# A change to a kernel

A Trainium2 kernel in raw Bass. Each change is traced through the code before it is run; then its result is given, and at the end why.

## The inputs

From the reference program:

~~~python
kernel_name = 'mk_gps_d1_gnn_r32_7ec29e'
~~~

The reference program's inputs, by name, type and shape:

~~~text
x: float32 [3125, 256]
src: int32 [50000]
dst: int32 [50000]
L0_gnn_W_self: float32 [256, 256]
L0_gnn_W_neigh: float32 [256, 256]
L0_mix_kln_weight: float32 [8, 1, 32]
L0_mix_kln_bias: float32 [8, 1, 32]
L0_mix_vln_weight: float32 [8, 1, 32]
L0_mix_vln_bias: float32 [8, 1, 32]
L0_ffn_gate_w: float32 [256, 16]
L0_ffn_gate_b: float32 [16]
L0_ffn_w1: float32 [16, 256, 512]
L0_ffn_w2: float32 [16, 256, 512]
L0_ffn_w3: float32 [16, 512, 256]
~~~

## The kernel

This version passes the check below. Parts that the changes do not touch are left out, as marked.

~~~python
from contextlib import ExitStack
import concourse.bass as bass
from concourse import mybir
F32 = mybir.dt.float32
F16 = mybir.dt.float16
I32 = mybir.dt.int32
U32 = mybir.dt.uint32
ALU = mybir.AluOpType
ACT = mybir.ActivationFunctionType
AX = mybir.AxisListType.X
ds = bass.ds
P = 128
# ... lines 13 to 16 left out
WSCALE = 32.0
def build(nc, x, src, dst, w_self, w_neigh, kln_w, kln_b, vln_w, vln_b,
          gate_w, gate_b, w1, w2, w3, out):
    N, D = x.shape
    TP = 125
    NT = N // TP
    BT = 5
    NB = NT // BT
# ... lines 25 to 30 stand in the diff
    HK = HID // P
    MAXT = 64
    RING = 4
    WPIECE = KC * HID
    WROW = 6 * WPIECE
    assert NT * TP == N and NG * GC * TP == NEDGE and (2 * N + NE * (P - 1)) // P <= MAXT
    hs_dram = nc.dram_tensor("h_sparse_pairs", (N, 2 * D), F16, kind="Internal").ap()
    y_dram = nc.dram_tensor("y_pairs", (N, 2 * D), F16, kind="Internal").ap()
    w_dram = nc.dram_tensor("expert_weight_pairs", (NE, P, WROW), F16, kind="Internal").ap()
    o_dram = nc.dram_tensor("expert_rows", (2 * N + MAXT * P, D), F32, kind="Internal").ap()
    with ExitStack() as ctx:
        def sb(name, shape, dt):
            return ctx.enter_context(nc.sbuf_tensor(name, shape, dt))
        def sem(name):
            return ctx.enter_context(nc.semaphore(name))
        x_sb = sb("x_sb", [TP, NT, D], F32)
        XN, ACC = NT * D, NT * (D + 1)
        arena = sb("arena", [P, XN + ACC], F32)
        xn = arena[0:TP, 0:XN].rearrange("p (t d) -> p t d", t=NT)
        acc = arena[0:TP, XN:XN + ACC].rearrange("p (t d) -> p t d", t=NT)
        wring = arena[:, 0:RING * WROW // 2].bitcast(F16)
        obuf = arena[0:TP, 0:2 * BT * 2 * D].rearrange("p (b t d) -> p b t d", b=2, t=BT)
        wn = sb("wn", [P, KC, D], F32)
        wmix = sb("wmix", [P, KC, D], F32)
        gw = sb("gw", [P, KC, NE], F32)
        ident = sb("ident", [P, P], F32)
        ident16 = sb("ident16", [P, P], F16)
        earlier = sb("earlier", [P, P], F32)
        earlier16 = sb("earlier16", [P, P], F16)
        ones = sb("ones", [P, P], F32)
        ones16 = sb("ones16", [P, P], F16)
        zeros = sb("zeros", [1, 512], F32)
        headmask = sb("headmask", [P, P], F32)
        iota = sb("iota", [TP, N], F32)
        thr = sb("thr", [P, NT - 1], F32)
        iota_tok = sb("iota_tok", [TP, NT, 2], F32)
        iota_slot = sb("iota_slot", [P, MAXT], F32)
        upto = sb("upto", [TP, NE, NE], F32)
        rows = sb("rows", [1, 2 * D + NE], F32)
# ... lines 70 to 87 stand in the diff
        mv = sb("mv", [TP, BT, 2], F32)
        ve = sb("ve", [TP, BT], F32)
        sd = sb("sd", [TP, BT], F32)
        rc = sb("rc", [TP, BT], F32)
        max8 = sb("max8", [TP, BT, 8], F32)
        zc = sb("zc", [TP, NH, HC], F32)
        sq = sb("sq", [TP, NH, HC], F32)
        z = sb("z", [TP, KC, P + 1], F32)
        hm = sb("hm", [TP, NH], F32)
        hv = sb("hv", [TP, NH], F32)
        hsd = sb("hsd", [TP, NH], F32)
        hr = sb("hr", [TP, NH], F32)
        kv1 = sb("kv1", [P, P], F32)
        kv2 = sb("kv2", [P, P], F32)
        xst = sb("xst", [TP, D], F32)
# ... lines 103 to 108 stand in the diff
        pick = sb("pick", [TP, NT, 2], F32)
        gap = sb("gap", [TP, NT], F32)
        wk = sb("wk", [TP, NT, 2], F32)
        ohe = sb("ohe", [TP, 2, NT, NE], F32)
        mask16 = sb("mask16", [TP, NT, NE], F16)
# ... lines 114 to 118 left out
        ends = sb("ends", [TP, NE], F32)
        starts = sb("starts", [TP, NE], F32)
        slot = sb("slot", [TP, NT, 2], F32)
        slot_i = sb("slot_i", [TP, NT, 2], I32)
# ... lines 123 to 131 stand in the diff
        tok = sb("tok", [P, MAXT], F32)
        tok_i = sb("tok_i", [P, MAXT], I32)
        tok_s = sb("tok_s", [P, MAXT], I32)
        wslot = sb("wslot", [P, MAXT], F32)
        eot = sb("eot", [1, MAXT], F32)
        ecmp = sb("ecmp", [1, MAXT, NE - 1], F32)
        tab_e = sb("tab_e", [1, MAXT], I32)
        tab_r = sb("tab_r", [1, MAXT], I32)
        tab_end = sb("tab_end", [1, NE + 2], I32)
        now_tok = sb("now_tok", [P, 2], I32)
        now_dst = sb("now_dst", [P, 2], I32)
        xg = sb("xg", [P, 2, 2 * D], F16)
        xT = sb("xT", [P, 2, 2 * KC, P], F16)
        act1 = wl[:, :].rearrange("p (b h) -> p b h", b=2)
        hid = wp[:, :, :].rearrange("p a n -> p (a n)").bitcast(F32).rearrange("p (b h) -> p b h", b=2)
        hT = sb("hT", [P, 2, 2, HID], F16)
        orow = sb("orow", [P, 2, D], F32)
        bank = [ctx.enter_context(nc.psum_tensor(f"bank{i}", [P, 512], F32)) for i in range(8)]
# ... lines 150 to 156 stand in the diff
        ps_pos = bank[4][0:TP, 0:NT * NE].rearrange("p (t e) -> p t e", t=NT)
        ps_cnt = bank[5][0:TP, 0:NE]
        ps_inv = bank[6][:, 0:2 * MAXT].rearrange("p (a s) -> p a s", a=2)
        ps_xT = [bank[0], bank[1]]
        ps_1 = [bank[2], bank[3]]
        ps_2 = [bank[4], bank[5]]
        ps_o = [bank[6], bank[7]]
# ... lines 164 to 170 left out
        s_cnt = sem("s_cnt")
# ... lines 172 to 183 left out
        s_mm = sem("s_mm")
        s_h = sem("s_h")
        s_sparse = sem("s_sparse")
        s_hi = sem("s_hi")
# ... lines 188 to 198 stand in the diff
        s_hsd = sem("s_hsd")
        s_z = sem("s_z")
        s_gram = sem("s_gram")
        s_kv = sem("s_kv")
        s_xst = sem("s_xst")
        s_xsTp = sem("s_xsTp")
# ... lines 205 to 214 stand in the diff
        s_y = sem("s_y")
        s_T2 = sem("s_T2")
        s_T2c = sem("s_T2c")
        s_lg = sem("s_lg")
# ... lines 219 to 249 left out
        def rows_of(dram, i):
            return dram.rearrange("(b t p) d -> b p t d", t=BT, p=TP)[i]
        def rows_dyn(dram, i):
            return dram.rearrange("(b t p) d -> p b t d", t=BT, p=TP)[:, ds(i, 1), :, :].rearrange(
# ... lines 254 to 266 stand in the diff
            sp.dma_start(e_i[:, 0, :], src.rearrange("(g e) -> g e", g=NG)).then_inc(s_edges, 16)
            sp.dma_start(e_i[:, 1, :], dst.rearrange("(g e) -> g e", g=NG)).then_inc(s_edges, 16)
            for i in range(1, NB):
                sp.wait_ge(s_x, 16 * i)
                sp.dma_start(x_sb[:, BT * i:BT * (i + 1), :], rows_of(x, i)).then_inc(s_x, 16)
            sp.dma_start(wmix[:, :, :], w_self.rearrange("(c p) n -> p c n", p=P)).then_inc(s_small, 16)
# ... lines 273 to 276 left out
            with nc.allow_non_contiguous_dma("512 channel weights"):
                for a, v in enumerate((kln_w, kln_b)):
                    sp.dma_start(kcol[:, a, :], v.rearrange("(c h) a d -> (h a d) c", c=KC)).then_inc(s_small, 16)
# ... lines 280 to 302 stand in the diff
                sp.dma_start(wring[:, e * WROW:(e + 1) * WROW], w_dram[e]).then_inc(s_we, 16)
                sp.wait_ge(s_we, 16 * (e + 1))
            sp.wait_ge(s_etab, 1)
            with nc.sync.Fori(RING, NE) as e:
                done = sp.value_load(tab_end[0:1, ds(e - RING, 1)], min_val=1, max_val=MAXT)
                sp.wait_ge(s_C, done)
                sp.nop(nofuse=True)
                sp.dma_start(wring[:, ds((e % RING) * WROW, WROW)],
                             w_dram[ds(e, 1), :, :].rearrange("a p n -> (a p) n")).then_inc(s_we, 16)
                sp.wait_ge(s_we, 16 * e + 16)
                sp.nop(nofuse=True)
            last_pair = sp.value_load(tab_end[0:1, NE:NE + 1], min_val=NE // 2 - 1, max_val=MAXT // 2 - 1)
# ... lines 315 to 318 left out
            for i in range(NB):
# ... lines 320 to 323 left out
        def _(pool):
            pool.sem_inc(s_lo5, 1)
            pool.sem_inc(s_lo2, 1)
# ... lines 327 to 347 left out
            g.affine_select(out=upto[:, :, :], in_=ones[0:TP, 0:1].unsqueeze(2).to_broadcast([TP, NE, NE]),
# ... lines 349 to 351 left out
            g.affine_select(out=headmask[:, :].rearrange("p (h d) -> p h d", d=HC),
                            in_=headmask[:, :].rearrange("p (h d) -> p h d", d=HC),
                            compare_op=ALU.is_ge, fill=0.0, base=HC - 1, pattern=[[HC, P // HC], [0, HC]],
# ... lines 355 to 357 left out
            def keep_xn(i):
                pool.wait_ge(s_y5, BT * i + BT)
                g.tensor_copy(xn[:, ds(BT * i, BT), :], y5[:, :, :]).then_inc(s_y5copied, 1)
            def low_halves(i, full, ready, signal):
                pool.wait_ge(ready, i + 1)
                g.tensor_tensor(pair5[:, :, 0:D], full[:, :, :], pair5[:, :, D:2 * D], ALU.subtract).then_inc(signal, 1)
            keep_xn(0)
            with g.Fori(0, NB - 1) as i:
                keep_xn(i + 1)
                low_halves(i, hsp5, s_hi, s_lo5)
# ... lines 368 to 375 stand in the diff
                                             bass.IndirectOffsetOnAxis(now_src[:, k:k + 1], 0)).then_inc(s_msg[k], 16)
            with g.Fori(0, NB) as i:
                low_halves(i, y5, s_hi2, s_lo2)
            wide = [TP, 2 * BT, MAXT]
            with g.Fori(0, NB) as i:
                pool.wait_ge(s_ohhi, i + 1)
                g.tensor_tensor(oh_val[:, :, 1, :], oh_hi[:, :, :],
                                wk[:, ds(BT * i, BT), :].rearrange("p t k -> p (t k)").unsqueeze(2).to_broadcast(wide),
                                ALU.mult).then_inc(s_ohw, 1)
            pool.wait_ge(s_etab, 1)
            pool.wait_ge(s_pairs2, 16 * (NB + 1))
# ... lines 387 to 407 left out
        def _(act):
            a = nc.scalar
            act.sem_inc(s_o, 2)
            def roots(i, ready, signal):
                act.wait_ge(ready, i + 1)
                a.activation(sd[:, :], ve[:, :], ACT.Sqrt).then_inc(signal, 1)
            def copy_T(i, k, ready, signal):
                act.wait_ge(ready, BT * i + k + 1)
                a.copy(yT[:, k, :, :], ps_T[k % 2]).then_inc(signal, 1)
            def high_halves(i, full, ready, stored, signal):
                act.wait_ge(ready, i + 1)
                act.wait_ge(stored, 16 * i + 16)
                a.copy(pair5[:, :, D:2 * D], full[:, :, :]).then_inc(signal, 1)
            def copy_h(i, k):
                act.wait_ge(s_mm, BT * i + k + 1)
                a.copy(acc[:, ds(BT * i + k, 1), 0:D].rearrange("p a d -> p (a d)"),
                       ps_h[k % 2][0:TP, 0:D]).then_inc(s_h, 1)
# ... lines 425 to 432 left out
            with a.Fori(0, NB - 1) as i:
                block_1(i + 1)
                high_halves(i, hsp5, s_sparse, s_pairs, s_hi)
            high_halves(NB - 1, hsp5, s_sparse, s_pairs, s_hi)
            for m, t in enumerate((srcT, dstT)):
                for k in range(GC):
                    act.wait_ge(s_eT, GC * (m + 1))
                    a.copy(t[:, :, k], ps_edge[0:TP, 128 * k:128 * k + NG] if m == 0 else
                           bank[3][0:TP, 128 * k:128 * k + NG]).then_inc(s_eTc, 1)
            act.wait_ge(s_eTc, 2 * GC)
            act.wait_ge(s_tabp, 1)
            a.copy(tab[0:1, 0:228], bank[2][0:1, 0:228]).then_inc(s_tab, 1)
            act.wait_ge(s_rowp, 2)
# ... lines 446 to 476 stand in the diff
                    copy_T(i, k, s_T2, s_T2c)
                act.wait_ge(s_pairs2, 16 * i + 16)
                a.copy(pair5[:, :, D:2 * D], y5[:, :, :]).then_inc(s_hi2, 1)
            act.wait_ge(s_gap, NB)
            a.activation(wk[:, :, 1], gap[:, :], ACT.Exp).then_inc(s_exp, 1)
            def index_in(r, b):
                a.copy(now_tok[:, b:b + 1], tok_s[:, ds(2 * r + b, 1)]).then_inc(s_now, 1)
            def silu(r, b):
                j = 2 * r + b
                act.wait_ge(s_h1, j + 1)
                a.activation(act1[:, b, :], ps_1[b][:, :], ACT.Silu, scale=1.0 / WSCALE).then_inc(s_silu, 1)
            def hid_high(r, b):
                act.wait_ge(s_hid, 2 * r + b + 1)
                a.copy(hT[:, b, 0, :], hid[:, b, :]).then_inc(s_hhi, 1)
            def rows_out(r, b, first=False):
                j = 2 * r + b
                if not first:
                    act.wait_ge(s_sc[b], 16 * r)
                a.copy(now_dst[:, b:b + 1], tok_i[:, ds(j, 1)])
                act.wait_ge(s_C, j + 1)
                a.activation(orow[:, b, :], ps_o[b][:, 0:D], ACT.Copy, scale=wslot[:, ds(j, 1)])
# ... lines 498 to 524 left out
            act.wait_ge(s_out, 16 * NB)
        @block.vector
        def _(dve):
            v = nc.vector
            def normalise(i, signal_var, wait_sd, signal_y):
# ... lines 530 to 536 left out
                v.tensor_scalar(ve[:, :], mv[:, :, 1], LN_EPS, None, ALU.add).then_inc(signal_var, 1)
# ... lines 538 to 543 left out
                for k in range(BT):
                    v.tensor_scalar(y5[:, k, :], x_sb[:, ds(BT * i + k, 1), :].rearrange("p a d -> p (a d)"),
                                    mv[:, k, 0:1], rc[:, k:k + 1], ALU.subtract, ALU.mult).then_inc(signal_y, 1)
# ... lines 547 to 553 left out
            def sparse(i):
# ... lines 555 to 558 left out
                for _ in range(TOPK // 8):
                    for k in range(BT):
                        v.max(max8[:, k, :], rep5[:, k, :])
                    dve.drain()
                    for k in range(BT):
                        v.match_replace(rep5[:, k, :], max8[:, k, :], rep5[:, k, :], TAKEN)
                    dve.drain()
                dve.wait_ge(s_lo5, i + 1)
                v.scalar_tensor_tensor(hsp5[:, :, :], rep5[:, :, :], TAKEN, acc[:, ds(BT * i, BT), 0:D],
                                       ALU.is_equal, ALU.mult).then_inc(s_sparse, 1)
# ... lines 569 to 571 left out
            v.tensor_copy(ident16[:, :], ident[:, :])
            v.tensor_copy(ones16[:, :], ones[:, :])
            v.tensor_copy(earlier16[:, :], earlier[:, :]).then_inc(s_consts2, 1)
            dve.wait_ge(s_ef, 1)
            v.tensor_reduce(lohi[:, 0:1], e_f[:, 1, :], AX, ALU.min)
            v.tensor_reduce(lohi[:, 1:2], e_f[:, 1, :], AX, ALU.max)
            dve.drain()
            for a_ in range(2):
                v.tensor_scalar(cmp[:, :], thr[0:NG, :], float(TP), lohi[:, a_:a_ + 1], ALU.mult, ALU.is_le)
# ... lines 581 to 589 stand in the diff
                dve.wait_ge(s_y5copied, i + 1)
                normalise(i + 1, s_var, s_sd, s_y5)
                sparse(i)
# ... lines 593 to 616 stand in the diff
                dve.drain()
                v.tensor_tensor(zc[:, :, :], heads, hm[:, :].unsqueeze(2).to_broadcast([TP, NH, HC]),
                                ALU.subtract).then_inc(s_zc, 1)
            def spread(t):
                dve.wait_ge(s_sq, t + 1)
                v.tensor_reduce(hv[:, :], sq[:, :, :], AX, ALU.add)
                dve.drain()
                v.tensor_scalar(hv[:, :], hv[:, :], 1.0 / (HC - 1), 1e-30, ALU.mult, ALU.max).then_inc(s_hv, 1)
            def scale(t):
                dve.wait_ge(s_hsd, t + 1)
                root_step(hv, hsd, hr)
                v.tensor_scalar(hsd[:, :], hr[:, :], 0.5, MIX_EPS, ALU.mult, ALU.add)
                dve.drain()
                v.reciprocal(hr[:, :], hsd[:, :])
                dve.drain()
                dve.wait_ge(s_gram, t + 1)
                v.tensor_tensor(z[:, :, 0:P].rearrange("p c (h d) -> p c h d", d=HC),
                                zc[:, :, :].rearrange("p (c h) d -> p c h d", c=KC),
                                hr[:, :].rearrange("p (c h) -> p c h", c=KC).unsqueeze(3).to_broadcast(
                                    [TP, KC, NH // KC, HC]), ALU.mult).then_inc(s_z, 1)
            def finish_kv():
                dve.wait_ge(s_gram, NT + 1)
                dve.wait_ge(s_small, 7 * 16)
                dve.wait_ge(s_row, 2)
                for c in range(KC):
                    vw = rowsb[:, c * P:(c + 1) * P]
                    vb = rowsb[:, D + c * P:D + (c + 1) * P]
                    v.tensor_scalar(kv2[:, :], vb, ps_gram[:, c, P:P + 1], None, ALU.mult)
                    v.tensor_tensor(kv1[:, :], ps_gram[:, c, 0:P], vw, ALU.mult)
                    dve.drain()
                    v.tensor_tensor(kv1[:, :], kv1[:, :], kv2[:, :], ALU.add)
                    dve.drain()
                    v.tensor_scalar(kv1[:, :], kv1[:, :], kcol[:, 0, c:c + 1], None, ALU.mult)
                    v.tensor_tensor(kv2[:, :], ps_srow[:, c, :], vw, ALU.mult)
                    dve.drain()
                    v.scalar_tensor_tensor(kv2[:, :], vb, float(N), kv2[:, :], ALU.mult, ALU.add)
                    dve.drain()
                    v.scalar_tensor_tensor(kv1[:, :], kv2[:, :], kcol[:, 1, c:c + 1], kv1[:, :], ALU.mult, ALU.add)
                    dve.drain()
                    v.tensor_tensor(kv1[:, :], kv1[:, :], headmask[:, :], ALU.mult)
                    dve.drain()
                    v.scalar_tensor_tensor(kv1[:, :], kv1[:, :], 1.0 / N, ident[:, :], ALU.mult, ALU.add)
                    dve.drain()
# ... lines 660 to 694 stand in the diff
            v.reciprocal(gap[:, :], rdeg[:, :])
            dve.drain()
            v.tensor_copy(rdeg[:, :], gap[:, :])
            dve.drain()
            dve.wait_ge(s_y5copied, NB)
            with v.Fori(0, NB) as i:
                for k in range(BT):
                    row = x_sb[:, ds(BT * i + k, 1), :].rearrange("p a d -> p (a d)")
                    v.scalar_tensor_tensor(row, acc[:, ds(BT * i + k, 1), 0:D].rearrange("p a d -> p (a d)"),
                                           rdeg[:, ds(BT * i + k, 1)], row, ALU.mult, ALU.add)
# ... lines 705 to 707 left out
                for k in range(BT):
                    dve.wait_ge(s_lg, BT * i + k + 1)
                    v.tensor_tensor(lg5[:, k, :], ps_h[k % 2][0:TP, 0:NE], rowsb[0:TP, 2 * D:], ALU.add).then_inc(s_lgc, 1)
# ... lines 711 to 725 left out
            v.tensor_tensor(mask16[:, :, :], ohe[:, 0, :, :], ohe[:, 1, :, :], ALU.add).then_inc(s_mask, 1)
# ... lines 727 to 766 left out
            with v.Fori(0, NB) as i:
# ... lines 768 to 770 left out
                v.tensor_tensor(oh_hi[:, :, :], iota[:, 0:MAXT].unsqueeze(1).to_broadcast([TP, 2 * BT, MAXT]),
                                spread_out(slot_hi).to_broadcast([TP, 2 * BT, MAXT]), ALU.is_equal).then_inc(s_ohhi, 1)
# ... lines 773 to 790 left out
            dve.wait_ge(s_invp, NB + 1)
# ... lines 792 to 805 left out
            def rows_T(r, b):
                dve.wait_ge(s_xTp, 2 * r + b + 3)
                v.tensor_copy(xT[:, b, :, :], ps_xT[b][:, 0:2 * P].bitcast(F16).rearrange(
                    "p (a m) -> p a m", a=2 * KC)).then_inc(s_xT, 1)
            def gated(r, b):
# ... lines 811 to 813 left out
                v.scalar_tensor_tensor(hid[:, b, :], ps_2[b][:, :], 1.0 / WSCALE, act1[:, b, :], ALU.mult,
                                       ALU.mult).then_inc(s_hid, 1)
            def hid_low(r, b):
                dve.wait_ge(s_hhi, 2 * r + b + 1)
                v.tensor_tensor(hT[:, b, 1, :], hid[:, b, :], hT[:, b, 0, :], ALU.subtract).then_inc(s_hlo, 1)
# ... lines 819 to 824 left out
            with v.Fori(0, last_pair) as r:
# ... lines 826 to 833 left out
            for i in range(NB):
                dve.wait_ge(s_ol[i % 2], 16 * (i // 2 + 1))
                for k in range(2):
                    last = v.tensor_tensor(x_sb[:, BT * i:BT * (i + 1), :], x_sb[:, BT * i:BT * (i + 1), :],
                                           obuf[:, i % 2, :, k * D:(k + 1) * D], ALU.add)
                    if k == 0:
                        dve.drain()
                last.then_inc(s_fin, 1)
# ... lines 842 to 848 stand in the diff
            def turn(i, k, ready, copied):
                pe.wait_ge(ready, BT * i + k + 1)
                for c in range(KC):
                    mm = t_.transpose(ps_T[k % 2][:, c, :], y5[:, k, c * P:(c + 1) * P], ident[0:TP, 0:TP])
                return mm
            def tile_product(i, k, w, width, copied):
                pe.wait_ge(copied, BT * i + k + 1)
                for c in range(KC):
                    mm = t_.matmul(ps_h[k % 2][0:TP, 0:width], yT[:, k, c, :], w[:, c, :],
                                   start=(c == 0), stop=(c == KC - 1))
                return mm
# ... lines 860 to 871 left out
            with t_.Fori(1, NB) as i:
# ... lines 873 to 876 left out
            for m in range(2):
                for k in range(GC):
                    t_.transpose((ps_edge if m == 0 else bank[3])[0:TP, 128 * k:128 * k + NG],
                                 e_f[:, m, k * TP:(k + 1) * TP], ident[0:NG, 0:NG]).then_inc(s_eT, 1)
            pe.wait_ge(s_cnt, 1)
            t_.matmul(bank[2][0:1, 0:128], lohi[:, 3:4], earlier[0:NG, :], start=True, stop=True)
            t_.matmul(bank[2][0:1, 128:228], lohi[:, 2:3], ident[0:NG, 0:NG], start=True, stop=True).then_inc(s_tabp, 1)
            pe.wait_ge(s_small, 7 * 16)
            t_.matmul(bank[0][:, :], ones[0:1, :], rows[:, 0:512], start=True, stop=True).then_inc(s_rowp, 1)
            t_.matmul(bank[1][:, 0:2 * D + NE - 512], ones[0:1, :], rows[:, 512:], start=True, stop=True).then_inc(s_rowp, 1)
            t_.matmul(ps_gram.rearrange("p c m -> p (c m)"), ones[0:1, :], zeros[:, 0:KC * (P + 1)], start=True,
# ... lines 888 to 939 stand in the diff
                block_products(i, s_y, s_T2, s_T2c, gw, NE, s_lg, s_lgc)
            pe.wait_ge(s_mask, 1)
            flat = ps_pos.rearrange("p t e -> p (t e)")
            t_.matmul(flat, earlier16[0:TP, 0:TP], mask16[:, :, :].rearrange("p t e -> p (t e)"), start=True,
                      stop=False, skip_group_check=True)
            for t in range(NT - 1):
                t_.matmul(ps_pos[:, t + 1:NT, :], ones16[0:TP, 0:TP],
                          mask16[:, t:t + 1, :].to_broadcast([TP, NT - 1 - t, NE]), start=False, stop=(t == NT - 2),
                          skip_group_check=True)
            for t in range(NT):
                mm = t_.matmul(ps_cnt, ones16[0:TP, 0:TP], mask16[:, t, :], start=(t == 0), stop=(t == NT - 1))
            mm.then_inc(s_pos, 1)
            t_.matmul(bank[6][:, 0:2 * MAXT], ones[0:1, :], zeros[:, 0:2 * MAXT], start=True, stop=True,
                      skip_group_check=True)
            with t_.Fori(0, NB) as i:
                pe.wait_ge(s_ohv, i + 1)
                pe.wait_ge(s_ohw, i + 1)
                for n in range(2 * BT):
                    mm = t_.matmul(bank[6][:, 0:2 * MAXT], oh_lo[:, n, :],
                                   oh_val[:, n, :, :].rearrange("p a s -> p (a s)"), start=False, stop=True,
                                   skip_group_check=True)
                mm.then_inc(s_invp, 1)
            pe.wait_ge(s_etab, 1)
            def turn_rows(r, b):
                pe.wait_ge(s_xg[b], 16 * r + 16)
                view = ps_xT[b][:, 0:2 * P].bitcast(F16).rearrange("p (a m) -> p a m", a=2 * KC)
                for n in range(2 * KC):
                    mm = t_.transpose(view[:, n, :], xg[:, b, n * P:(n + 1) * P], ident16[:, :])
                mm.then_inc(s_xTp, 1)
            def ring_of(j):
                return pe.value_load(tab_r[0:1, ds(j, 1)], min_val=0, max_val=RING - 1)
            def up(r, b):
# ... lines 972 to 976 left out
                for n, (ps, done) in enumerate(((ps_1[b], s_h1), (ps_2[b], s_h2))):
                    for h in range(HK):
                        first = True
                        for c in range(KC):
                            for wpart, xpart in ((0, 1), (0, 0), (1, 1)):
                                at = (2 * n + wpart) * WPIECE + c * HID + h * P
                                mm = t_.matmul(ps[:, h * P:(h + 1) * P], wring[:, ds(off + at, P)],
                                               xT[:, b, KC * xpart + c, :], start=first,
                                               stop=(c == KC - 1 and wpart == 1))
                                first = False
                    mm.then_inc(done, 1)
            def down(r, b):
# ... lines 989 to 992 left out
                first = True
                for h in range(HK):
                    for hpart, wpart in ((0, 0), (0, 1), (1, 0)):
                        at = (4 + wpart) * WPIECE + h * D
                        mm = t_.matmul(ps_o[b][:, 0:D], hT[:, b, hpart, h * P:(h + 1) * P], wring[:, ds(off + at, D)],
                                       start=first, stop=(h == HK - 1 and hpart == 1))
                        first = False
                mm.then_inc(s_C, 1)
# ... lines 1001 to 1029 left out
    for i, (shape, dtype) in enumerate(_OUTS):
# ... lines 1031 to 1036 left out
~~~

## The check

Each version is built for the chip and then run in the instruction-level simulator with its race detector on. The run must end, and the outputs must be finite and agree with the reference within bounds. A version can fail by a data race, a semaphore race, a deadlock, NaN or inf, wrong values, a read of memory that it has not written, or a refusal by the build. The simulator fills memory that was never written with NaN and refuses most reads of bytes that still belong to an earlier tile.

## Change 1, to the kernel above

~~~diff
--- before.py
+++ after.py
@@ -25,6 +25,7 @@
     KC = D // P
     NEDGE = src.shape[0]
     GC = 4
+    GR = 4
     NG = NEDGE // (GC * TP)
     NH, _, HC = kln_w.shape
     NE, _, HID = w1.shape
@@ -70,18 +71,20 @@
         rowsb = sb("rowsb", [P, 2 * D + NE], F32)
         kcol = sb("kcol", [P, 2, KC], F32)
         e_i = sb("e_i", [NG, 2, GC * TP], I32)
-        rep5 = sb("rep5", [TP, BT, D], F32)
+        rep5_all = sb("rep5", [P, BT * D], F32)
+        rep5 = rep5_all[0:TP, :].rearrange("p (t d) -> p t d", t=BT)
         e_f = sb("e_f", [NG, 2, GC * TP], F32)
         srcT = sb("srcT", [TP, NG, GC], F32)
         dstT = sb("dstT", [TP, NG, GC], F32)
         lohi = sb("lohi", [NG, 4], F32)
         cmp = sb("cmp", [NG, NT - 1], F32)
         tab = sb("tab", [1, 256], I32)
-        now_src = sb("now_src", [TP, 2 * GC], I32)
-        msg = sb("msg", [TP, 2 * GC, 2 * D + 2], F16)
-        oh_dst = sb("oh_dst", [TP, GC, TP], F16)
+        now_src = sb("now_src", [TP, GR * GC], I32)
+        msg = sb("msg", [TP, GR * GC, 2 * D + 2], F16)
+        oh_dst = sb("oh_dst", [TP, 3, GC, TP], F16)
         y5 = sb("y5", [TP, BT, D], F32)
-        hsp5 = sb("hsp5", [TP, BT, D], F32)
+        hsp5_all = sb("hsp5", [P, BT * D], F32)
+        hsp5 = hsp5_all[0:TP, :].rearrange("p (t d) -> p t d", t=BT)
         pair5 = sb("pair5", [TP, BT, 2 * D], F16)
         yT = sb("yT", [P, BT, KC, TP], F32)
         stats = sb("stats", [TP, BT, 6], F32)
@@ -103,6 +106,8 @@
         xsT = sb("xsT", [P, KC, TP], F32)
         wl = sb("wl", [P, WPIECE], F32)
         wp = sb("wp", [P, 2, WPIECE], F16)
+        wl_ring = [wl[:, :], rep5_all[:, 0:WPIECE]]
+        wp_ring = [wp[:, :, :], hsp5_all[:, 0:WPIECE].bitcast(F16).rearrange("p (a n) -> p a n", a=2)]
         rdeg = sb("rdeg", [TP, NT], F32)
         lg5 = sb("lg5", [TP, BT, NE], F32)
         mi5 = sb("mi5", [TP, BT, 8], U32)
@@ -123,9 +128,11 @@
         sl_i = sb("sl_i", [TP, 2, NT, 2], I32)
         slot_hi = sb("slot_hi", [TP, NT, 2], F32)
         slot_lo = sb("slot_lo", [TP, NT, 2], F32)
-        oh_lo = sb("oh_lo", [TP, 2 * BT, P], F32)
-        oh_hi = sb("oh_hi", [TP, 2 * BT, MAXT], F32)
-        oh_val = sb("oh_val", [TP, 2 * BT, 2, MAXT], F32)
+        onehots = msg[:, :, :].rearrange("p k d -> p (k d)").bitcast(F32)
+        oh_lo = onehots[:, 0:2 * BT * P].rearrange("p (n s) -> p n s", n=2 * BT)
+        oh_hi = onehots[:, 2 * BT * P:2 * BT * (P + MAXT)].rearrange("p (n s) -> p n s", n=2 * BT)
+        oh_val = onehots[:, 2 * BT * (P + MAXT):2 * BT * (P + 3 * MAXT)].rearrange(
+            "p (n a s) -> p n a s", n=2 * BT, a=2)
         inv = sb("inv", [P, 2, MAXT], F32)
         free = sb("free", [P, MAXT], F32)
         dest = sb("dest", [P, MAXT], F32)
@@ -150,7 +157,8 @@
         ps_T = [bank[0][:, 0:KC * TP].rearrange("p (c t) -> p c t", c=KC),
                 bank[1][:, 0:KC * TP].rearrange("p (c t) -> p c t", c=KC)]
         ps_h = [bank[2], bank[3]]
-        ps_item = bank[4]
+        ps_first = [bank[1], bank[4]]
+        ps_more = bank[7]
         ps_gram = bank[5][:, 0:KC * (P + 1)].rearrange("p (c m) -> p c m", c=KC)
         ps_srow = bank[6][:, 0:D].rearrange("p (c m) -> p c m", c=KC)
         ps_edge = bank[7]
@@ -188,11 +196,12 @@
         s_lo5 = sem("s_lo5")
         s_pairs = sem("s_pairs")
         s_idx = sem("s_idx")
-        s_msg = [sem(f"s_msg{k}") for k in range(2 * GC)]
+        s_msg = [sem(f"s_msg{k}") for k in range(GR * GC)]
         s_grp = sem("s_grp")
         s_oh = sem("s_oh")
-        s_item = sem("s_item")
-        s_added = sem("s_added")
+        s_first = sem("s_first")
+        s_ohm = sem("s_ohm")
+        s_more = sem("s_more")
         s_zc = sem("s_zc")
         s_sq = sem("s_sq")
         s_hv = sem("s_hv")
@@ -205,10 +214,10 @@
         s_xsT = sem("s_xsT")
         s_mixp = sem("s_mixp")
         s_u = sem("s_u")
-        s_wl = sem("s_wl")
+        s_wl = [sem(f"s_wl{b}") for b in range(2)]
         s_whi = sem("s_whi")
         s_wsplit = sem("s_wsplit")
-        s_wst = sem("s_wst")
+        s_wst = [sem(f"s_wst{b}") for b in range(2)]
         s_x1 = sem("s_x1")
         s_var2 = sem("s_var2")
         s_sd2 = sem("s_sd2")
@@ -254,13 +263,15 @@
                 "p a t d -> p (a t) d")
         def last_user(i, k):
             return BT * i + k - 1 if k >= 2 else (BT * i if k == 0 else BT * i - 1)
-        SEGS = [(0, 16, True, 0), (16, 25, True, 1), (25, 32, False, 1), (32, 48, False, 2), (48, 50, False, None)]
-        NIT = NG // 2
-        assert SEGS[-1][1] == NIT and NIT == 2 * NT
+        SEGS = [(0, 8, True, 0), (8, 12, True, 1), (12, 16, False, 1), (16, 24, False, 2)]
+        NIT = NG // GR
+        PREP = 12
+        assert SEGS[-1][1] == NIT - 1 and 2 * PREP + 1 == NT and NE * 3 == 2 * (NIT - 1)
         @block.sync
         def _(sp):
             sp.sem_inc(s_pairs, 16)
-            sp.sem_inc(s_wst, 16)
+            for b in range(2):
+                sp.sem_inc(s_wst[b], 16)
             sp.sem_inc(s_pairs2, 16)
             sp.dma_start(x_sb[:, 0:BT, :], rows_of(x, 0)).then_inc(s_x, 16)
             sp.dma_start(wn[:, :, :], w_neigh.rearrange("(c p) n -> p c n", p=P)).then_inc(s_w, 16)
@@ -280,23 +291,27 @@
             with nc.sync.Fori(0, NB) as i:
                 sp.wait_ge(s_lo5, i + 2)
                 sp.dma_start(rows_dyn(hs_dram, i), pair5[:, :, :]).then_inc(s_pairs, 16)
+            sp.wait_ge(s_lo5, NB + 1)
+            sp.wait_ge(s_pairs, 16 * (NB + 1))
             for lo, hi, _, m in SEGS:
-                if m is None:
-                    continue
                 w = (w1, w2, w3)[m]
                 with nc.sync.Fori(lo, hi) as it:
-                    e = nc.s_assert_within(it - 16 * m, 0, NE - 1)
-                    sp.wait_ge(s_wsplit, it + 1)
-                    sp.dma_start(wl[:, :].rearrange("p (c n) -> p c n", c=w.shape[1] // P),
-                                 w.rearrange("e (c p) n -> p e c n", p=P)[:, ds(e, 1), :, :].rearrange(
-                                     "p a c n -> p (a c) n")).then_inc(s_wl, 16)
-                    sp.wait_ge(s_wsplit, it + 2)
-                    sp.dma_start(w_dram[ds(e, 1), :, 2 * m * WPIECE:2 * (m + 1) * WPIECE].rearrange("a p n -> (a p) n"),
-                                 wp[:, :, :].rearrange("p a n -> p (a n)")).then_inc(s_wst, 16)
+                    for b in range(2):
+                        e = nc.s_assert_within(2 * it + b - NE * m, 0, NE - 1)
+                        sp.wait_ge(s_wsplit, 2 * it + b + 1)
+                        sp.dma_start(wl_ring[b].rearrange("p (c n) -> p c n", c=w.shape[1] // P),
+                                     w.rearrange("e (c p) n -> p e c n", p=P)[:, ds(e, 1), :, :].rearrange(
+                                         "p a c n -> p (a c) n")).then_inc(s_wl[b], 16)
+                    for b in range(2):
+                        e = nc.s_assert_within(2 * it + b - NE * m, 0, NE - 1)
+                        sp.wait_ge(s_wsplit, 2 * it + b + 3)
+                        sp.dma_start(w_dram[ds(e, 1), :, 2 * m * WPIECE:2 * (m + 1) * WPIECE].rearrange(
+                            "a p n -> (a p) n"), wp_ring[b].rearrange("p a n -> p (a n)")).then_inc(s_wst[b], 16)
             with nc.sync.Fori(0, NB) as i:
                 sp.wait_ge(s_lo2, i + 2)
                 sp.dma_start(rows_dyn(y_dram, i), pair5[:, :, :]).then_inc(s_pairs2, 16)
-            sp.wait_ge(s_wst, 16 * (3 * NE + 1))
+            for b in range(2):
+                sp.wait_ge(s_wst[b], 16 * (3 * NE // 2 + 1))
             sp.wait_ge(s_x1, NB)
             sp.wait_ge(s_u, NT)
             for e in range(RING):
@@ -368,8 +383,8 @@
             low_halves(NB - 1, hsp5, s_hi, s_lo5)
             pool.wait_ge(s_pairs, 16 * (NB + 1))
             with g.Fori(0, NIT) as it:
-                for q in range(2):
-                    pool.wait_ge(s_idx, 2 * it + q + 1)
+                for q in range(GR):
+                    pool.wait_ge(s_idx, GR * it + q + 1)
                     pool.nop(nofuse=True)
                     for k in range(GC * q, GC * (q + 1)):
                         g.indirect_dma_start(msg[:, k, 0:2 * D], None, hs_dram,
@@ -446,31 +461,46 @@
             a.copy(rowsb[:, 0:512], bank[0][:, :]).then_inc(s_row, 1)
             a.copy(rowsb[:, 512:], bank[1][:, 0:2 * D + NE - 512]).then_inc(s_row, 1)
             def sources(it, q):
-                act.wait_ge(s_grp, 2 * it + q + 1)
+                act.wait_ge(s_grp, GR * it + q + 1)
                 a.copy(now_src[:, GC * q:GC * (q + 1)],
-                       srcT[:, ds(2 * it + q, 1), :].rearrange("p a k -> p (a k)")).then_inc(s_idx, 1)
+                       srcT[:, ds(GR * it + q, 1), :].rearrange("p a k -> p (a k)")).then_inc(s_idx, 1)
+            def squares(t):
+                act.wait_ge(s_zc, t + 1)
+                a.activation(sq[:, :, :], zc[:, :, :], ACT.Square).then_inc(s_sq, 1)
+            def head_roots(t):
+                act.wait_ge(s_hv, t + 1)
+                a.activation(hsd[:, :], hv[:, :], ACT.Sqrt).then_inc(s_hsd, 1)
+            def take_xn(t):
+                act.wait_ge(s_xsTp, t + 1)
+                a.copy(xst[:, :], xn[:, ds(t, 1), :].rearrange("p a d -> p (a d)")).then_inc(s_xst, 1)
+            def take_xsT(t):
+                act.wait_ge(s_xsTp, t + 2)
+                a.copy(xsT[:, :, :], ps_T[0]).then_inc(s_xsT, 1)
+            def high_weights(it, b):
+                act.wait_ge(s_wl[b], 16 * it + 16)
+                act.wait_ge(s_wst[b], 16 * it + 16)
+                a.mul(wp_ring[b][:, 0, :], wl_ring[b], WSCALE).then_inc(s_whi, 1)
+            for q in range(GR):
+                sources(0, q)
+            squares(0)
+            head_roots(0)
             for lo, hi, prepare, m in SEGS:
-                t0 = 0 if prepare else NT
-                with a.Fori(lo - t0, hi - t0) as t:
-                    it = t + t0
-                    sources(it, 0)
-                    if prepare:
-                        act.wait_ge(s_zc, t + 1)
-                        a.activation(sq[:, :, :], zc[:, :, :], ACT.Square).then_inc(s_sq, 1)
-                    else:
-                        act.wait_ge(s_xsTp, t + 1)
-                        a.copy(xst[:, :], xn[:, ds(t, 1), :].rearrange("p a d -> p (a d)")).then_inc(s_xst, 1)
-                    sources(it, 1)
-                    if prepare:
-                        act.wait_ge(s_hv, t + 1)
-                        a.activation(hsd[:, :], hv[:, :], ACT.Sqrt).then_inc(s_hsd, 1)
-                    else:
-                        act.wait_ge(s_xsTp, t + 2)
-                        a.copy(xsT[:, :, :], ps_T[0]).then_inc(s_xsT, 1)
-                    if m is not None:
-                        act.wait_ge(s_wl, 16 * it + 16)
-                        act.wait_ge(s_wst, 16 * it + 16)
-                        a.mul(wp[:, 0, :], wl[:, :], WSCALE).then_inc(s_whi, 1)
+                with a.Fori(lo, hi) as it:
+                    for h in range(2):
+                        t = 2 * it + h + 1 if prepare else 2 * (it - PREP) + h
+                        if prepare:
+                            squares(t)
+                        else:
+                            take_xn(t)
+                        sources(it + 1, 2 * h)
+                        if prepare:
+                            head_roots(t)
+                        else:
+                            take_xsT(t)
+                        high_weights(it, h)
+                        sources(it + 1, 2 * h + 1)
+            take_xn(NT - 1)
+            take_xsT(NT - 1)
             with a.Fori(0, NB) as i:
                 roots(i, s_var2, s_sd2)
                 for k in range(BT):
@@ -581,9 +611,7 @@
                 dve.drain()
                 v.tensor_reduce(lohi[:, 2 + a_:3 + a_], cmp[:, :], AX, ALU.add)
                 dve.drain()
-            v.tensor_tensor(lohi[:, 3:4], lohi[:, 3:4], lohi[:, 2:3], ALU.subtract)
-            dve.drain()
-            v.tensor_scalar(lohi[:, 3:4], lohi[:, 3:4], 1.0, None, ALU.add).then_inc(s_cnt, 1)
+            v.tensor_tensor(lohi[:, 3:4], lohi[:, 3:4], lohi[:, 2:3], ALU.subtract).then_inc(s_cnt, 1)
             with v.Fori(0, NB - 1) as i:
                 dve.wait_ge(s_x, 16 * i + 32)
                 dve.wait_ge(s_T, BT * i + BT)
@@ -593,24 +621,34 @@
             sparse(NB - 1)
             dve.drain()
             v.memset(acc[:, :, :], 0.0)
-            def group(it, q):
-                gi = 2 * it + q
-                first = dve.value_load(tab[0:1, ds(gi, 1)], min_val=0, max_val=NG * NT)
-                end = dve.value_load(tab[0:1, ds(gi + 1, 1)], min_val=1, max_val=NG * NT)
-                tile0 = dve.value_load(tab[0:1, ds(gi + 128, 1)], min_val=0, max_val=NT - 1)
-                with v.Fori(first, end) as item:
-                    tile = nc.s_assert_within(item - first + tile0, 0, NT - 1)
-                    dve.drain()
-                    v.tensor_tensor(
-                        oh_dst[:, :, :],
-                        iota[:, ds(tile * TP, TP)].unsqueeze(1).to_broadcast([TP, GC, TP]),
-                        dstT[:, ds(gi, 1), :].rearrange("p a k -> p (a k)").unsqueeze(2).to_broadcast([TP, GC, TP]),
-                        ALU.is_equal).then_inc(s_oh, 1)
-                    dve.wait_ge(s_item, item + 1)
-                    v.tensor_tensor(acc[:, ds(tile, 1), :].rearrange("p a d -> p (a d)"), ps_item[0:TP, 0:D + 1],
-                                    acc[:, ds(tile, 1), :].rearrange("p a d -> p (a d)"), ALU.add)
-            def centre(t):
-                heads = xn[:, ds(t, 1), :].rearrange("p a (h c) -> p (a h) c", c=HC)
+            def ids(gi):
+                return dstT[:, ds(gi, 1), :].rearrange("p a k -> p (a k)").unsqueeze(2).to_broadcast([TP, GC, TP])
+            def tile_ids(tile):
+                return iota[:, ds(tile * TP, TP)].unsqueeze(1).to_broadcast([TP, GC, TP])
+            def onehots_of(gi, tile0, b):
+                dve.drain()
+                v.tensor_tensor(oh_dst[:, b, :, :], tile_ids(tile0), ids(gi), ALU.is_equal).then_inc(s_oh, 1)
+            def add_to(tile, ps):
+                v.tensor_tensor(acc[:, ds(tile, 1), :].rearrange("p a d -> p (a d)"), ps[0:TP, 0:D + 1],
+                                acc[:, ds(tile, 1), :].rearrange("p a d -> p (a d)"), ALU.add)
+            def sums(gi, b, tile0, first, end):
+                dve.wait_ge(s_first, gi + 1)
+                add_to(tile0, ps_first[b])
+                with v.If(first < end):
+                    with v.Fori(first, end) as item:
+                        tile = nc.s_assert_within(item - first + tile0 + 1, 0, NT - 1)
+                        dve.drain()
+                        v.tensor_tensor(oh_dst[:, 2, :, :], tile_ids(tile), ids(gi), ALU.is_equal).then_inc(s_ohm, 1)
+                        dve.wait_ge(s_more, item + 1)
+                        add_to(tile, ps_more)
+            def load_table(it, n):
+                more = [dve.value_load(tab[0:1, ds(GR * it + q, 1)], min_val=0, max_val=NG * NT)
+                        for q in range(GR + 1)]
+                tile0 = [dve.value_load(tab[0:1, ds(GR * it + q + 128, 1)], min_val=0, max_val=NT - 1)
+                         for q in range(n)]
+                return more, tile0
+            def centre(n, tile):
+                heads = xn[:, ds(tile, 1), :].rearrange("p a (h c) -> p (a h) c", c=HC)
                 v.tensor_reduce(hm[:, :], heads, AX, ALU.add)
                 dve.drain()
                 v.tensor_scalar(hm[:, :], hm[:, :], 1.0 / HC, None, ALU.mult)
@@ -660,35 +698,52 @@
                     v.tensor_tensor(wmix[:, c, c * P:(c + 1) * P], wmix[:, c, c * P:(c + 1) * P], kv1[:, :], ALU.add)
                     dve.drain()
                 v.tensor_copy(kv2[:, 0:1], kv1[:, 0:1]).then_inc(s_kv, 1)
-            def low_weights(it):
-                dve.wait_ge(s_whi, it + 1)
-                v.scalar_tensor_tensor(wp[:, 1, :], wl[:, :], WSCALE, wp[:, 0, :], ALU.mult,
+            def low_weights(it, b):
+                dve.wait_ge(s_whi, 2 * it + b + 1)
+                v.scalar_tensor_tensor(wp_ring[b][:, 1, :], wl_ring[b], WSCALE, wp_ring[b][:, 0, :], ALU.mult,
                                        ALU.subtract).then_inc(s_wsplit, 1)
             def mixed(t):
                 dve.wait_ge(s_mixp, t + 1)
                 v.tensor_tensor(x_sb[:, ds(t, 1), :].rearrange("p a d -> p (a d)"), ps_h[0][0:TP, 0:D],
                                 x_sb[:, ds(t, 1), :].rearrange("p a d -> p (a d)"), ALU.add).then_inc(s_u, 1)
-            dve.sem_inc(s_wsplit, 1)
+            dve.sem_inc(s_wsplit, 2)
             dve.wait_ge(s_tab, 1)
             dve.wait_ge(s_eTc, 2 * GC)
+            tile0 = dve.value_load(tab[0:1, 128:129], min_val=0, max_val=NT - 1)
+            onehots_of(0, tile0, 0)
+            centre(0, NT - 1)
+            spread(0)
+            scale(0)
             for lo, hi, prepare, m in SEGS:
-                t0 = 0 if prepare else NT
-                with v.Fori(lo - t0, hi - t0) as t:
-                    it = t + t0
-                    if prepare:
-                        centre(t)
-                    group(it, 0)
-                    if prepare:
-                        spread(t)
-                    if m is not None:
-                        low_weights(it)
-                    if prepare:
-                        scale(t)
-                    group(it, 1)
-                    if not prepare:
-                        mixed(t)
-                if hi == NT:
+                with v.Fori(lo, hi) as it:
+                    more, tile0 = load_table(it, GR + 1)
+                    for h in range(2):
+                        n = 2 * it + h + 1
+                        if prepare:
+                            centre(n, n - 1)
+                        for q in (2 * h, 2 * h + 1):
+                            gi = GR * it + q
+                            onehots_of(gi + 1, tile0[q + 1], (q + 1) % 2)
+                            sums(gi, q % 2, tile0[q], more[q], more[q + 1])
+                            if q % 2 == 0:
+                                if prepare:
+                                    spread(n)
+                                low_weights(it, h)
+                            elif prepare:
+                                scale(n)
+                            else:
+                                mixed(2 * (it - PREP) + h)
+                if hi == PREP:
                     finish_kv()
+            more, tile0 = load_table(NIT - 1, GR)
+            for q in range(GR):
+                gi = GR * (NIT - 1) + q
+                if q < GR - 1:
+                    onehots_of(gi + 1, tile0[q + 1], (q + 1) % 2)
+                else:
+                    dve.drain()
+                sums(gi, q % 2, tile0[q], more[q], more[q + 1])
+            mixed(NT - 1)
             dve.drain()
             v.tensor_scalar(rdeg[:, :], acc[:, :, D], 1.0, None, ALU.max)
             dve.drain()
@@ -842,7 +897,7 @@
         @block.tensor
         def _(pe):
             t_ = nc.tensor
-            pe.sem_inc(s_grp, 2)
+            pe.sem_inc(s_grp, GR)
             pe.sem_inc(s_invp, 1)
             pe.sem_inc(s_xTp, 2)
             pe.wait_ge(s_consts2, 1)
@@ -888,52 +943,69 @@
                       stop=True, skip_group_check=True)
             t_.matmul(ps_srow.rearrange("p c m -> p (c m)"), ones[0:1, :], zeros[:, 0:D], start=True, stop=True,
                       skip_group_check=True).then_inc(s_gram, 1)
-            def group(it, q):
-                gi = 2 * it + q
-                first = pe.value_load(tab[0:1, ds(gi, 1)], min_val=0, max_val=NG * NT)
-                end = pe.value_load(tab[0:1, ds(gi + 1, 1)], min_val=1, max_val=NG * NT)
+            def product(onehot, ps, q):
+                for k in range(GC):
+                    row = msg[:, GC * q + k, :]
+                    t_.matmul(ps[0:TP, 0:D + 1], oh_dst[:, onehot, k, :], row[:, D:2 * D + 1],
+                              start=(k == 0), stop=False, skip_group_check=True)
+                    mm = t_.matmul(ps[0:TP, 0:D], oh_dst[:, onehot, k, :], row[:, 0:D],
+                                   start=False, stop=(k == GC - 1), skip_group_check=True)
+                return mm
+            def group(it, q, more):
                 for k in range(GC * q, GC * (q + 1)):
                     pe.wait_ge(s_msg[k], 16 * it + 16)
+                pe.wait_ge(s_oh, GR * it + q + 1)
                 pe.nop(nofuse=True)
-                with t_.Fori(first, end) as item:
-                    pe.wait_ge(s_oh, item + 1)
-                    for k in range(GC):
-                        row = msg[:, GC * q + k, :]
-                        t_.matmul(ps_item[0:TP, 0:D + 1], oh_dst[:, k, :], row[:, D:2 * D + 1],
-                                  start=(k == 0), stop=False, skip_group_check=True)
-                        mm = t_.matmul(ps_item[0:TP, 0:D], oh_dst[:, k, :], row[:, 0:D],
-                                       start=False, stop=(k == GC - 1), skip_group_check=True)
-                    mm.then_inc(s_item, 1)
+                product(q % 2, ps_first[q % 2], q).then_inc(s_first, 1)
+                with t_.If(more[q] < more[q + 1]):
+                    with t_.Fori(more[q], more[q + 1]) as item:
+                        pe.wait_ge(s_ohm, item + 1)
+                        product(2, ps_more, q).then_inc(s_more, 1)
                 pe.drain().then_inc(s_grp, 1)
+            def load_table(it):
+                return [pe.value_load(tab[0:1, ds(GR * it + q, 1)], min_val=0, max_val=NG * NT)
+                        for q in range(GR + 1)]
+            def gram(n):
+                pe.wait_ge(s_z, n + 1)
+                for c in range(KC):
+                    t_.matmul(ps_gram[:, c, :], z[:, c, 0:P], z[:, c, :], start=False, stop=True,
+                              skip_group_check=True)
+                t_.matmul(ps_srow, ones[0:TP, :], z[:, :, 0:P], start=False, stop=True,
+                          skip_group_check=True).then_inc(s_gram, 1)
+            def turn_xn(t):
+                pe.wait_ge(s_xst, t + 1)
+                for c in range(KC):
+                    mm = t_.transpose(ps_T[0][:, c, :], xst[:, c * P:(c + 1) * P], ident[0:TP, 0:TP])
+                mm.then_inc(s_xsTp, 1)
+            def mix(t):
+                pe.wait_ge(s_xsT, t + 1)
+                for c in range(KC):
+                    mm = t_.matmul(ps_h[0][0:TP, 0:D], xsT[:, c, :], wmix[:, c, :], start=(c == 0),
+                                   stop=(c == KC - 1))
+                mm.then_inc(s_mixp, 1)
             pe.wait_ge(s_tab, 1)
+            gram(0)
             for lo, hi, prepare, _ in SEGS:
-                if lo == NT:
+                if lo == PREP:
                     pe.wait_ge(s_kv, 1)
                     pe.wait_ge(s_row, 2)
                     pe.sem_inc(s_xsTp, 1)
-                t0 = 0 if prepare else NT
-                with t_.Fori(lo - t0, hi - t0) as t:
-                    it = t + t0
-                    group(it, 0)
-                    if prepare:
-                        pe.wait_ge(s_z, t + 1)
-                        for c in range(KC):
-                            t_.matmul(ps_gram[:, c, :], z[:, c, 0:P], z[:, c, :], start=False, stop=True,
-                                      skip_group_check=True)
-                        t_.matmul(ps_srow, ones[0:TP, :], z[:, :, 0:P], start=False, stop=True,
-                                  skip_group_check=True).then_inc(s_gram, 1)
-                    else:
-                        pe.wait_ge(s_xst, t + 1)
-                        for c in range(KC):
-                            mm = t_.transpose(ps_T[0][:, c, :], xst[:, c * P:(c + 1) * P], ident[0:TP, 0:TP])
-                        mm.then_inc(s_xsTp, 1)
-                    group(it, 1)
-                    if not prepare:
-                        pe.wait_ge(s_xsT, t + 1)
-                        for c in range(KC):
-                            mm = t_.matmul(ps_h[0][0:TP, 0:D], xsT[:, c, :], wmix[:, c, :], start=(c == 0),
-                                           stop=(c == KC - 1))
-                        mm.then_inc(s_mixp, 1)
+                with t_.Fori(lo, hi) as it:
+                    more = load_table(it)
+                    for h in range(2):
+                        group(it, 2 * h, more)
+                        if not prepare:
+                            turn_xn(2 * (it - PREP) + h)
+                        group(it, 2 * h + 1, more)
+                        if prepare:
+                            gram(2 * it + h + 1)
+                        else:
+                            mix(2 * (it - PREP) + h)
+            more = load_table(NIT - 1)
+            for q in range(GR):
+                group(NIT - 1, q, more)
+            turn_xn(NT - 1)
+            mix(NT - 1)
             block_products(0, s_y, s_T2, s_T2c, gw, NE, s_lg, s_lgc)
             with t_.Fori(1, NB) as i:
                 pe.wait_ge(s_lgc, BT * i)
~~~

### Trace

1. Hunks in order.
 - `GR = 4`. `rep5` and `hsp5` become 125-row views of [P, BT*D] tensors. `now_src` and `msg` go from 8 to 16 slots; `oh_dst` goes to 3 planes.
 - `wl_ring`/`wp_ring` put a second weight slot on `rep5_all`/`hsp5_all`. `oh_lo`, `oh_hi`, `oh_val` become views of `msg`.
 - `ps_item` (bank 4) becomes `ps_first` (banks 1, 4) and `ps_more` (bank 7).
 - Semaphores: 16 `s_msg`; `s_first`, `s_ohm`, `s_more` are new; `s_wl`, `s_wst` are pairs.
 - `SEGS`, `NIT`, `PREP`; SP weight loads/stores two at a time; Pool gathers GR groups per trip.
 - ACT, DVE and PE loops are rebuilt with prologue and epilogue. `lohi[:, 3]` loses its +1.

2. Sizes. `2 * PREP + 1 == NT` gives NT=25, so NB=5. The old `NIT == 2 * NT` gives NG=100, so NIT=25; `NE * 3 == 48` gives NE=16. `act1` must match a 512-wide bank and `hT` has width HID, so WPIECE=1024, HID=512, KC=2, D=256. `rep5_all` has 1280 fp32 and takes 1024; `hsp5_all[:, 0:1024]` bitcast gives 2048 fp16 = 2×1024. `msg` has 16*514=8224 fp16 = 4112 fp32; the one-hots need 10*(128+192)=3200. SBUF change: +8224 +2000 +32 −12800, a shrink.

3. Table. `earlier` now sums (last tile − first tile), so `tab[g]` counts extra tiles before g. `item - first + tile0 + 1` runs from tile0+1 to the last tile, and tile0 goes to `add_to(tile0, ps_first[b])`. Every tile is covered once. The largest reads are tab[4*24+4]=tab[100] and tab[224] in the loop, tab[227] in the epilogue; 228 entries are copied. A group with one tile has first==end, and `If(first < end)` skips the loop on both engines.

4. Is `oh_dst` overwritten while PE reads it? `onehots_of(gi+1)` writes plane (gi+1)%2, last read by product gi−1; DVE has passed `dve.wait_ge(s_first, gi + 1)` for gi−1. Plane 2 is rewritten only after `s_more` for the previous item. GR is even, so q%2 equals gi%2. Total `s_oh` is 1+96+3=100, and group 99 waits for 100. Exact.

5. Is `ps_first` overwritten while DVE reads it? Product gi+2 reuses the bank of gi and waits `s_oh` ≥ gi+3. That increment comes from `onehots_of(gi+2)`, issued in DVE trip gi+1, behind `sums(gi)` and a `dve.drain()`. For bank 7, the next product waits `s_ohm`, issued behind a drain after the previous `add_to`. Successive adds to one `acc` tile also have a drain between them, in the epilogue through the `else: dve.drain()`.

6. Bank 1 also holds the row broadcast, which ACT copies into `rowsb[:, 512:]`. Does group 0 wait for that read? It waits `s_msg[0..3]`; those gathers wait `s_idx` ≥ 1, which ACT raises in `sources(0, 0)`, after the `rowsb` copy in its own program. The Trainium skill gives ScalarE a strict FIFO queue, and `gram(0)` additionally waits on a `head_roots(0)` chain from the same queue. Ordered. Bank 7 held `ps_edge`: DVE waits `s_eTc` 2*GC before its first `s_ohm`. At the far end, `turn` writes bank 1 only behind `s_y`, which DVE raises after all sums; bank 4 as `ps_pos` sits behind `s_mask`.

7. Message slots. `s_grp` starts at 4, so `sources(0,0..3)` pass; `sources(1,0)` needs 5, after group 0's `pe.drain()`. The last, `sources(24,3)`, needs 100 = 4+96, raised by group (23,3). `s_msg[k]` counts 16*it+16 for one gather per slot.

8. Weight ring. At it=0 loads need `s_wsplit` 1 and 2, met by `sem_inc(s_wsplit, 2)`; stores need 3 and 4. At it=1 loads need 3 and 4, after low_weights of each slot. At it=23 the last store needs 50=2+48. ACT's write waits `s_wst[b]` 16*it+16, with 16 preset, so it follows the previous store. Final `s_wst[b]` is 16*25, as SP awaits. Experts: 0..15, then 16..31 minus 16, then 32..47 minus 32. Each semaphore has one DMA in flight, so none of the warned-about shared counts arises.

9. Can the load into `rep5_all` hit live data? SP first waits `s_lo5` ≥ 6, raised by `low_halves(NB - 1)`, which reads `hsp5` and follows `s_hi` and hence the last `s_sparse`. ACT's write into `hsp5_all` follows that load through `s_wl[1]`. Rows 125–127 are filled before any read of them. Whether an unseen later line uses `rep5` cannot be seen.

10. The prologue reads tile 24 first: `centre(0, NT - 1)`. Block 4 of `xn` comes from Pool's `keep_xn(4)`, and the DVE loop waited `s_y5copied` only up to 4. Is that a race? `sparse(4)` waits `s_lo5` ≥ 5; with one preset, the fifth is `low_halves(3)`, which Pool runs after `keep_xn(4)`. Each Q7 core finishes its share of one instruction before the next, and the Trainium skill says completion gathers all eight cores, so that increment implies the copy landed. Tiles 0..23 follow as n−1 for n=1..24; all 25 are used once.

11. Prepare loop. ACT goes squares, sources(2h), roots, weights, sources(2h+1); DVE goes centre, sums(2h), spread, low_weights, sums(2h+1), scale; PE goes two groups then gram. `spread` needs squares, already before sources; `s_whi` needs group 2h finished, which needs only DVE's completed sums. No cycle. `scale(n)` needs `s_gram` n+1, met by the preset matmul plus grams 0..n−1; `finish_kv` needs 26=1+25, the last gram at it=11, h=1. From one round to the next, `hsd`, `hv`, `sq` are rewritten only after the next `s_zc`/`s_hv`.

12. Mixing. t=0..23, then 24. `s_xsTp` preset 1: `take_xn(24)` needs 25, `take_xsT(24)` needs 26; both are produced. Bank 2: can `mix(t)` overwrite before `mixed(t-1)` reads? `mix(t)` follows group 4it+2h+1, whose `s_oh` DVE raises after `mixed(t-1)` and a drain. For t=24, group 99's one-hot is issued after `mixed(23)`. Bank 0 is rewritten by `turn_xn(t)` after `mix(t-1)` waited `s_xsT`.

13. Alias of the one-hots on `msg`: DVE writes them after every `s_first`/`s_more` wait, hence after all message reads and gathers; Pool's half follows `s_ohhi`. The initial fill of the ones columns is in left-out lines.

14. Legality: Pool never touches PSUM, every add takes one PSUM input, and ring operands start at partition 0. DVE now holds ten loaded table values across a trip; the Trainium skill does not say how many registers exist. That and the engine `If` are residual build risks.

15. No fault follows from the printed lines. The riskiest new access is product 0 into bank 1, closed by the `s_idx` increment in `sources(0, 0)` after the `rowsb` copy; next is tile 24's early read, closed by `dve.wait_ge(s_lo5, i + 1)`. The version is expected to pass.

Verdict before the run: it passes the check (chance of passing: 83 in 100).

### Result

The version passed the check.

## Why change 1 passed

A near version failed with a data race:

~~~text
RaceCondition: Single-core race (core 0)
READ(arena) without proper synchronization with prior op WRITE(arena) which is DVE instruction #939, but this READ is only synchronized with DVE instructions through #938.
Prior Instruction I-3751 : DVE TensorTensor out=[dt.float32@arena_set:R[DVE_tmp_3758][[12825, 125], [1, 257]]] in=[dt.float32@bank1_set:[[512, 125], [1, 257]], dt.float32@arena_set:R[DVE_tmp_3758][[12825, 125], [1, 257]]] op=AluOpType.add 
Current Instruction I-3805 : DVE TensorTensor out=[dt.float32@arena_set:R[DVE_tmp_3812][[12825, 125], [1, 257]]] in=[dt.float32@bank4_set:[[512, 125], [1, 257]], dt.float32@arena_set:R[DVE_tmp_3812][[12825, 125], [1, 257]]] op=AluOpType.add 
~~~

From that version to this one:

~~~diff
--- before.py
+++ after.py
@@ -741,4 +741,6 @@
                 if q < GR - 1:
                     onehots_of(gi + 1, tile0[q + 1], (q + 1) % 2)
+                else:
+                    dve.drain()
                 sums(gi, q % 2, tile0[q], more[q], more[q + 1])
             mixed(NT - 1)
~~~

The easiest place to break is the last group of the epilogue. Elsewhere `onehots_of` begins with `dve.drain()`, so each `add_to` finishes before the next group's add reads `acc`. Group 99 has no next one-hot, so at q=3 that call and its drain go missing; `else:` / `dve.drain()` puts the drain back.

The near version lacks those two lines. Its message pairs an add from bank 1 into `arena` with a later add from bank 4. In the epilogue q=2 uses `ps_first[0]` (bank 1) and q=3 uses `ps_first[1]` (bank 4); 257 is D+1. So the pair is likely `sums(98)` then `sums(99)`, on one `acc` tile shared by both groups.

`dve.wait_ge(s_first, gi + 1)` does not cover this. PE starts group 99 on `s_oh` 100, which `onehots_of(99)` raises before `sums(98)`. That likely explains "only synchronized with DVE instructions through #938" while the add is #939.

The rule comes from the message and agrees with the Trainium skill's VectorE page: on the Vector engine, a read after a write needs more than program order. The near version was not run on a chip.

The trace in hindsight. The forecast was right. Step 5 decided it: "in the epilogue through the `else: dve.drain()`" is the line whose absence made the near version race. Step 15 ranked bank 1 and tile 24 as riskier and did not name it.

Step 3 is false in "tab[4*24+4]=tab[100] and tab[224] in the loop": the loop ends at it=23, so its largest reads are tab[96] and tab[224]; tab[100] and tab[227] belong to the epilogue.

The pass settles step 14's doubt that the build might refuse ten loaded values or the `If`. Step 9's unseen later use of `rep5` and step 13's ones columns rested on left-out lines; the pass shows no failure from either in the simulator.

To carry over. When a pipelined loop is peeled and its last trip skips a call, check whether that call also carried the drain that separated two read-modify-write adds on the same engine.
